# Graph layer with layer norm, mean of edges, perceptron and residual

A Trainium2 kernel in raw Bass, and a series of changes to it. Each change is traced through the code, then its result is given.

The kernel walks the nodes in tiles of 512 rows (`TILE = SUB * P`), the last tile shifted back so that it ends at row N. For each tile the sync queue loads node rows into `X[b]` and four windows of 128 edges into `ER[b]` and `DW[b]`; the window starts come from a search over `dst`, and when `flag_i` is nonzero three engines first build the means of all edges in DRAM. The vector engine makes statistics, one-hot matrices and all low halves but those of the edges, which GPSIMD makes; GPSIMD makes the scale and shift, the means and the residual input `XB[b]`; the scalar engine makes the activations and high halves. The tensor engine forms edge sums, transposes and both layers in PSUM, and the vector engine adds `XB[b]` into `O[b]`, which the sync queue stores. Buffers indexed by `b` alternate between even and odd tiles, and explicit semaphores counted per tile order all engines.

## The inputs

The reference program's inputs, by name, type and shape:

~~~text
x: float32 [50000, 256]
src: int32 [25000]
dst: int32 [25000]
edge_attr_64: float32 [25000, 64]
L0_gnn_W1: float32 [320, 512]
L0_gnn_b1: float32 [512]
L0_gnn_W2: float32 [512, 256]
L0_gnn_b2: float32 [256]
~~~

## The kernel

This version passes the check below.

~~~python
from contextlib import ExitStack
import concourse.bass as bass
from concourse import mybir
ALU = mybir.AluOpType
ACT = mybir.ActivationFunctionType
AX_X = mybir.AxisListType.X
F32 = mybir.dt.float32
F32R = mybir.dt.float32r
BF16 = mybir.dt.bfloat16
I32 = mybir.dt.int32
U32 = mybir.dt.uint32
P = 128
SUB = 4
TILE = SUB * P
EPS = 1e-5
def past(eng, sem, value):
    if not isinstance(value, int) or value > 0:
        eng.wait_ge(sem, value)
def build(nc, x, src, dst, edge_attr, w1, b1, w2, b2, out):
    N, D = x.shape
    E, DE = edge_attr.shape
    H = w1.shape[1]
    CD, CH = D // P, H // P
    assert w1.shape[0] == DE + D and w2.shape == (H, D) and 2 * DE == P and CD == 2 and CH == 4
    TILES = -(-N // TILE)
    LAST = N - TILE
    NEW = (TILES - 1) * TILE - LAST
    assert TILES % 2 == 0 and N % TILE
    EP, GR = 125, 10
    ER_ = E // EP
    GP = ER_ // GR
    assert EP * GP * GR == E
    KS = SUB + 1
    CAP = E - P
    SLOTS = E // EP
    NQ = 16
    BLOCKS = N // (EP * NQ)
    assert BLOCKS * EP * NQ == N
    with ExitStack() as ctx:
        def sb(name, shape, dt=F32):
            return ctx.enter_context(nc.sbuf_tensor(name, shape, dt))
        def ps(name, shape, dt=F32):
            return ctx.enter_context(nc.psum_tensor(name, shape, dt))
        def sem(name):
            return ctx.enter_context(nc.semaphore(name))
        ident = sb("ident", [P, P])
        iota_row = sb("iota_row", [P, P])
        part_id = sb("part_id", [P, 1])
        base = sb("base", [P, TILES, SUB])
        half = sb("half", [P, SUB])
        eps = sb("eps", [P, SUB])
        ones_bf = sb("ones_bf", [P, 1], BF16)
        ones_f = sb("ones_f", [P, 1])
        b2_row = sb("b2_row", [P, D])
        w1_raw = sb("w1_raw", [P, CD, H])
        wa_raw = sb("wa_raw", [P, H])
        b1_raw = sb("b1_raw", [P, H])
        w2_raw = sb("w2_raw", [P, CH, D])
        w1_hi = sb("w1_hi", [P, CD, H], F32R)
        w1_lo = sb("w1_lo", [P, CD, H], F32R)
        wa_hi = sb("wa_hi", [P, H], F32R)
        wb_lo = sb("wb_lo", [P, H], F32R)
        b1_hi = sb("b1_hi", [P, H], F32R)
        w2_hi = sb("w2_hi", [P, CH, D], F32R)
        w2_lo = sb("w2_lo", [P, CH, D], F32R)
        dst_a = sb("dst_a", [EP, ER_], I32)
        dst_b = sb("dst_b", [EP, ER_], I32)
        lasts = sb("lasts", [EP, GP])
        thresholds = sb("thresholds", [EP, KS, TILES])
        below = sb("below", [EP, GP, KS * TILES], BF16)
        falls = sb("falls", [EP, ER_])
        fall = sb("fall", [EP, 1])
        start_f = sb("start_f", [1, KS * TILES])
        start_i = sb("start_i", [1, KS * TILES], I32)
        end_f = sb("end_f", [1, SUB * TILES])
        reach = sb("reach", [1, SUB * TILES])
        longest = sb("longest", [1, 1])
        misfit = sb("misfit", [1, 1])
        flag_f = sb("flag_f", [1, 1])
        flag_i = sb("flag_i", [1, 1], I32)
        X = [sb(f"X{b}", [P, SUB, D]) for b in range(2)]
        XB = [sb(f"XB{b}", [P, SUB, D]) for b in range(2)]
        O = [sb(f"O{b}", [P, SUB, D]) for b in range(2)]
        HN = [sb(f"HN{b}", [P, SUB, D]) for b in range(2)]
        stats = [sb(f"stats{b}", [P, SUB, 6]) for b in range(2)]
        mv = [sb(f"mv{b}", [P, SUB, 2]) for b in range(2)]
        veps = [sb(f"veps{b}", [P, SUB]) for b in range(2)]
        negm = [sb(f"negm{b}", [P, SUB]) for b in range(2)]
        rstd = [sb(f"rstd{b}", [P, SUB]) for b in range(2)]
        shift = [sb(f"shift{b}", [P, SUB]) for b in range(2)]
        ER = [sb(f"ER{b}", [P, SUB, DE]) for b in range(2)]
        DW = [sb(f"DW{b}", [P, SUB], I32) for b in range(2)]
        rel = [sb(f"rel{b}", [P, SUB]) for b in range(2)]
        ES = [sb(f"ES{b}", [P, SUB, 2 * DE + 2], F32R) for b in range(2)]
        OH = [sb(f"OH{b}", [P, SUB, P], F32R) for b in range(2)]
        cnt = sb("cnt", [P, SUB])
        rcp = sb("rcp", [P, SUB])
        SS = sb("SS", [P, SUB, 2 * DE + 2])
        sums = sb("sums", [P, SUB, DE])
        AG = sb("AG", [P, SUB, 2, DE])
        HT_hi = sb("HT_hi", [P, CD, TILE], F32R)
        HT_lo = sb("HT_lo", [P, CD, TILE], F32R)
        QA = sb("QA", [P, TILE], F32R)
        QB = sb("QB", [P, TILE], F32R)
        H1_hi = sb("H1_hi", [P, CH, TILE], F32R)
        H1_lo = sb("H1_lo", [P, CH, TILE], F32R)
        g_dst = sb("g_dst", [EP, 1], I32)
        g_dstf = sb("g_dstf", [EP, 1])
        g_row = sb("g_row", [EP, EP])
        g_same = sb("g_same", [EP, EP])
        g_earlier = sb("g_earlier", [EP, EP])
        g_count = sb("g_count", [EP, 1])
        g_move = sb("g_move", [EP, 1])
        g_idx = sb("g_idx", [EP, 1], I32)
        g_edges = sb("g_edges", [EP, DE + 1])
        g_old = sb("g_old", [EP, DE + 1])
        g_new = sb("g_new", [EP, DE + 1])
        g_blk = sb("g_blk", [EP, NQ, DE + 1])
        g_cnt = sb("g_cnt", [EP, NQ, 1])
        g_rcp = sb("g_rcp", [EP, NQ, 1])
        g_mean = sb("g_mean", [EP, NQ, DE])
        g_ids = sb("g_ids", [EP, N // EP], I32)
        g_sums_dram = nc.dram_tensor("g_sums_dram", (N + EP, DE + 1), F32).ap()
        g_means_dram = nc.dram_tensor("g_means_dram", (N, DE), F32).ap()
        g_ids_dram = nc.dram_tensor("g_ids_dram", (N, 1), I32).ap()
        PH = [ps(f"PH{c}", [P, TILE]) for c in range(CD)]
        PA = ps("PA", [P, TILE])
        PS = ps("PS", [P, 2, 256])
        P1 = [ps(f"P1{i}", [P, TILE]) for i in range(2)]
        P2 = [ps(f"P2{i}", [P, 2, D]) for i in range(2)]
        s_const = sem("s_const")
        s_w = [sem(f"s_w{i}") for i in range(4)]
        s_zero = sem("s_zero")
        s_dst = sem("s_dst")
        s_whi = sem("s_whi")
        s_wlo = sem("s_wlo")
        s_below = sem("s_below")
        s_fall = sem("s_fall")
        s_found = sem("s_found")
        s_srch = sem("s_srch")
        s_start = sem("s_start")
        s_x = [sem(f"s_x{b}") for b in range(2)]
        s_win = [sem(f"s_win{b}") for b in range(2)]
        s_xb = sem("s_xb")
        s_stats = sem("s_stats")
        s_mv = sem("s_mv")
        s_pool = sem("s_pool")
        s_norm = sem("s_norm")
        s_ln = sem("s_ln")
        s_rel = sem("s_rel")
        s_ehi = sem("s_ehi")
        s_elo = sem("s_elo")
        s_oh = sem("s_oh")
        s_sum = sem("s_sum")
        s_sc = sem("s_sc")
        s_cnt = sem("s_cnt")
        s_rcp = sem("s_rcp")
        s_hl = sem("s_hl")
        s_agg = sem("s_agg")
        s_th = sem("s_th")
        s_ta = sem("s_ta")
        s_hhi = sem("s_hhi")
        s_hlo = sem("s_hlo")
        s_qhi = sem("s_qhi")
        s_qlo = sem("s_qlo")
        s_l1 = sem("s_l1")
        s_1hi = sem("s_1hi")
        s_1lo = sem("s_1lo")
        s_l2 = sem("s_l2")
        s_fin = sem("s_fin")
        s_out = [sem(f"s_out{b}") for b in range(2)]
        s_gz = sem("s_gz")
        s_gstep = sem("s_gstep")
        s_gclear = sem("s_gclear")
        s_gnum = sem("s_gnum")
        s_gin = sem("s_gin")
        s_gold = sem("s_gold")
        s_gv = sem("s_gv")
        s_gp = sem("s_gp")
        s_gput = sem("s_gput")
        s_gn = sem("s_gn")
        s_gnv = sem("s_gnv")
        s_gout = sem("s_gout")
        s_gid = sem("s_gid")
        s_gst = sem("s_gst")
        block = ctx.enter_context(nc.Block())
        @block.sync
        def _(sp):
            sp.wait_ge(s_zero, 1)
            sp.dma_start(dst_a[:], dst.rearrange("(p r) -> p r", p=EP)).then_inc(s_dst, 16)
            sp.dma_start(dst_b[0:EP - 1, :],
                         dst[1:1 + (EP - 1) * ER_].rearrange("(p r) -> p r", r=ER_)).then_inc(s_dst, 16)
            sp.dma_start(dst_b[EP - 1:EP, 0:ER_ - 1],
                         dst[1 + (EP - 1) * ER_:E].rearrange("(p r) -> p r", p=1)).then_inc(s_dst, 16)
            def load_x(t, b):
                past(sp, s_ln, SUB * (t - 1))
                past(sp, s_xb, t - 1)
                past(sp, s_elo, t - 1)
                past(sp, s_rel, t - 1)
                first = LAST if isinstance(t, int) and t == TILES - 1 else t * TILE
                rows = x[first:first + TILE, :] if isinstance(t, int) else x[bass.ds(first, TILE), :]
                sp.dma_start(X[b][:], rows.rearrange("(j p) d -> p j d", p=P)).then_inc(s_x[b], 16)
            flag = []
            def load_windows(t, b):
                where = [start_i[0:1, t + k * TILES:t + k * TILES + 1] if isinstance(t, int)
                         else start_i[0:1, bass.ds(t + k * TILES, 1)] for k in range(SUB)]
                with sp.If(flag[0] == 0):
                    for k in range(SUB):
                        s = sp.value_load(where[k], min_val=0, max_val=CAP)
                        sp.dma_start(ER[b][:, k, :], edge_attr[bass.ds(s, P), :]).then_inc(s_win[b], 16)
                        sp.dma_start(DW[b][:, k:k + 1],
                                     dst[bass.ds(s, P)].rearrange("(p o) -> p o", o=1)).then_inc(s_win[b], 16)
                with sp.Else():
                    for k in range(SUB):
                        s = sp.value_load(where[k], min_val=0, max_val=N - P)
                        sp.dma_start(ER[b][:, k, :], g_means_dram[bass.ds(s, P), :]).then_inc(s_win[b], 16)
                        sp.dma_start(DW[b][:, k:k + 1], g_ids_dram[bass.ds(s, P), :]).then_inc(s_win[b], 16)
            def store(t, b):
                sp.wait_ge(s_fin, 2 * t + 2)
                if isinstance(t, int) and t == TILES - 1:
                    j, p = NEW // P, NEW % P
                    rows = out[N - TILE + NEW:N - TILE + (j + 1) * P, :]
                    sp.dma_start(rows, O[b][p:P, j, :]).then_inc(s_out[b], 16)
                    sp.dma_start(out[N - TILE + (j + 1) * P:N, :].rearrange("(j p) d -> p j d", p=P),
                                 O[b][:, j + 1:SUB, :]).then_inc(s_out[b], 16)
                else:
                    rows = out[t * TILE:(t + 1) * TILE, :] if isinstance(t, int) else out[bass.ds(t * TILE, TILE), :]
                    sp.dma_start(rows.rearrange("(j p) d -> p j d", p=P), O[b][:]).then_inc(s_out[b], 16)
            load_x(0, 0)
            load_x(1, 1)
            sp.wait_ge(s_start, 1)
            flag.append(sp.value_load(flag_i[0:1, 0:1], min_val=0, max_val=1 << 20))
            with sp.If(flag[0] != 0):
                sp.wait_ge(s_gout, 16 * BLOCKS)
                sp.wait_ge(s_gid, 16)
                sp.wait_ge(s_gst, 1)
            load_windows(0, 0)
            load_windows(1, 1)
            load_x(2, 0)
            load_windows(2, 0)
            for t in range(2):
                load_x(t + 3, (t + 3) % 2)
                load_windows(t + 3, (t + 3) % 2)
                store(t, t % 2)
            with sp.Fori(1, TILES // 2 - 2) as i:
                for h in range(2):
                    load_x(2 * i + (h + 3), (h + 3) % 2)
                    load_windows(2 * i + (h + 3), (h + 3) % 2)
                    store(2 * i + h, h)
            for t in range(TILES - 4, TILES):
                if t + 3 < TILES:
                    load_x(t + 3, (t + 3) % 2)
                    load_windows(t + 3, (t + 3) % 2)
                store(t, t % 2)
            sp.wait_ge(s_out[0], 16 * (TILES // 2))
            sp.wait_ge(s_out[1], 16 * (TILES // 2 + 1))
        @block.gpsimd
        def _(pool):
            pool.memset(dst_b[:], 1 << 20).then_inc(s_zero, 1)
            pool.memset(b1_raw[:], 0.0).then_inc(s_zero, 1)
            pool.iota(thresholds[:], pattern=[[P, KS], [TILE, TILES]], base=0, channel_multiplier=0,
                      allow_small_or_imprecise_dtypes=True).then_inc(s_zero, 1)
            pool.wait_ge(s_zero, 3)
            pool.iota(thresholds[:, :, TILES - 1:TILES], pattern=[[P, KS], [0, 1]], base=LAST, channel_multiplier=0,
                      allow_small_or_imprecise_dtypes=True).then_inc(s_const, 1)
            pool.memset(ones_bf[:], 1.0).then_inc(s_const, 1)
            pool.memset(ones_f[:], 1.0).then_inc(s_const, 1)
            pool.iota(iota_row[:], pattern=[[1, P]], base=0, channel_multiplier=0,
                      allow_small_or_imprecise_dtypes=True).then_inc(s_const, 1)
            pool.iota(part_id[:], pattern=[[0, 1]], base=0, channel_multiplier=1,
                      allow_small_or_imprecise_dtypes=True).then_inc(s_const, 1)
            pool.memset(half[:], -0.5).then_inc(s_const, 1)
            pool.memset(eps[:], EPS).then_inc(s_const, 1)
            pool.iota(base[:], pattern=[[TILE, TILES], [P, SUB]], base=0, channel_multiplier=0,
                      allow_small_or_imprecise_dtypes=True).then_inc(s_const, 1)
            pool.wait_ge(s_const, 8)
            pool.iota(base[:, TILES - 1, :], pattern=[[P, SUB]], base=LAST, channel_multiplier=0,
                      allow_small_or_imprecise_dtypes=True).then_inc(s_const, 1)
            for b in range(2):
                pool.memset(ES[b][:, :, 2 * DE:].bitcast(F32), 1.0).then_inc(s_const, 1)
            pool.wait_ge(s_const, 11)
            pool.memset(QB[DE:P, :].bitcast(F32), 1.0).then_inc(s_const, 1)
            pool.wait_ge(s_const, 12)
            pool.memset(ident[:], 0.0).then_inc(s_const, 1)
            pool.wait_ge(s_const, 13)
            pool.affine_select(out=ident[:], in_=ident[:], compare_op=ALU.not_equal, fill=1.0, base=0,
                               pattern=[[-1, P]], channel_multiplier=1).then_inc(s_const, 1)
            def norm(t, b):
                pool.wait_ge(s_mv, SUB * t + SUB)
                past(pool, s_ln, SUB * (t - 1))
                pool.tensor_tensor(veps[b][:], mv[b][:, :, 1], eps[:], ALU.add).then_inc(s_pool, 1)
                pool.tensor_scalar(negm[b][:], mv[b][:, :, 0], -1.0, None, ALU.mult).then_inc(s_pool, 1)
                pool.wait_ge(s_pool, 3 * t + 2)
                pool.tensor_tensor(rstd[b][:], veps[b][:], half[:], ALU.pow).then_inc(s_pool, 1)
                pool.wait_ge(s_pool, 3 * t + 3)
                pool.tensor_tensor(shift[b][:], negm[b][:], rstd[b][:], ALU.mult).then_inc(s_norm, 1)
            def edges(t, b):
                pool.wait_ge(s_ehi, t + 1)
                pool.tensor_tensor(ES[b][:, :, DE:2 * DE], ER[b][:], ES[b][:, :, 0:DE],
                                   ALU.subtract).then_inc(s_elo, 1)
            def residual_in(t, b):
                past(pool, s_fin, 2 * (t - 1))
                pool.wait_ge(s_x[b], 16 * (t // 2 + 1) if isinstance(t, int) else 8 * t + (16 - 8 * b))
                pool.tensor_tensor(XB[b][:], X[b][:], b2_row[:].unsqueeze(1).to_broadcast([P, SUB, D]),
                                   ALU.add).then_inc(s_xb, 1)
            def means(t):
                pool.wait_ge(s_sc, 2 * t + 2)
                pool.tensor_tensor(sums[:], SS[:, :, 0:DE], SS[:, :, DE:2 * DE], ALU.add).then_inc(s_hl, 1)
                pool.wait_ge(s_hl, t + 1)
                pool.wait_ge(s_rcp, t + 1)
                past(pool, s_ta, t)
                pool.tensor_tensor(AG[:], sums[:].unsqueeze(2).to_broadcast([P, SUB, 2, DE]),
                                   rcp[:].unsqueeze(2).unsqueeze(3).to_broadcast([P, SUB, 2, DE]),
                                   ALU.mult).then_inc(s_agg, 1)
            pool.wait_ge(s_w[3], 48)
            pool.wait_ge(s_start, 1)
            flag = pool.value_load(flag_i[0:1, 0:1], min_val=0, max_val=1 << 20)
            with pool.If(flag != 0):
                zero = below[:, 0:GP // 2, :].rearrange("p a b -> p (a b)").bitcast(F32)
                width = zero.shape[1]
                pool.wait_ge(s_found, 1)
                pool.memset(zero, 0.0).then_inc(s_gz, 1)
                pool.wait_ge(s_gz, 1)
                flat = g_sums_dram.rearrange("n d -> (n d)")
                total = (N + EP) * (DE + 1)
                per = total // EP
                assert per * EP == total
                rows = flat.rearrange("(p r) -> p r", p=EP)
                pieces = [(a, min(a + width, per)) for a in range(0, per, width)]
                for a, z in pieces:
                    pool.dma_start(rows[:, a:z], zero[:, 0:z - a]).then_inc(s_gclear, 16)
                pool.iota(g_ids[:], pattern=[[1, N // EP]], base=0, channel_multiplier=N // EP).then_inc(s_gnum, 1)
                pool.wait_ge(s_gnum, 1)
                pool.dma_start(g_ids_dram.rearrange("(p r) o -> p (r o)", p=EP), g_ids[:]).then_inc(s_gid, 16)
                pool.memset(g_edges[:, DE:DE + 1], 1.0).then_inc(s_gz, 1)
                pool.wait_ge(s_gz, 2)
                pool.wait_ge(s_gclear, 16 * len(pieces))
                with pool.Fori(0, SLOTS) as i:
                    pool.dma_start(g_edges[:, 0:DE], edge_attr[bass.ds(i * EP, EP), :]).then_inc(s_gin, 16)
                    pool.dma_start(g_dst[:], dst[bass.ds(i * EP, EP)].rearrange("(p o) -> p o", o=1)).then_inc(s_gin, 16)
                    pool.wait_ge(s_gin, 32 * i + 32)
                    pool.sem_inc(s_gstep, 1)
                    pool.indirect_dma_start(g_old[:], None, g_sums_dram[:, :],
                                            bass.IndirectOffsetOnAxis(ap=g_dst[:].bitcast(U32), axis=0)).then_inc(s_gold, 16)
                    pool.wait_ge(s_gv, 9 * i + 9)
                    pool.sem_inc(s_gstep, 1)
                    pool.indirect_dma_start(g_sums_dram[:, :],
                                            bass.IndirectOffsetOnAxis(ap=g_idx[:].bitcast(U32), axis=0),
                                            g_new[:], None).then_inc(s_gput, 16)
                    pool.wait_ge(s_gput, 16 * i + 16)
                with pool.Fori(0, BLOCKS) as i:
                    pool.dma_start(g_blk[:], g_sums_dram[bass.ds(i * (EP * NQ), EP * NQ), :]
                                   .rearrange("(p q) d -> p q d", p=EP)).then_inc(s_gn, 16)
                    pool.wait_ge(s_gnv, 3 * i + 3)
                    pool.dma_start(g_means_dram[bass.ds(i * (EP * NQ), EP * NQ), :]
                                   .rearrange("(p q) d -> p q d", p=EP), g_mean[:]).then_inc(s_gout, 16)
                    pool.wait_ge(s_gout, 16 * i + 16)
            norm(0, 0)
            edges(0, 0)
            residual_in(0, 0)
            means(0)
            norm(1, 1)
            edges(1, 1)
            residual_in(1, 1)
            for t in range(2):
                means(t + 1)
                norm(t + 2, t % 2)
                edges(t + 2, t % 2)
                residual_in(t + 2, t % 2)
            with pool.Fori(1, TILES // 2 - 1) as i:
                for h in range(2):
                    means(2 * i + (h + 1))
                    norm(2 * i + (h + 2), h)
                    edges(2 * i + (h + 2), h)
                    residual_in(2 * i + (h + 2), h)
            means(TILES - 1)
        @block.scalar
        def _(act):
            act.dma_start(b2_row[:], b2.rearrange("(o d) -> o d", o=1).to_broadcast([P, D])).then_inc(s_w[3], 16)
            act.dma_start(w1_raw[:], w1[DE:DE + D, :].rearrange("(c p) h -> p c h", p=P)).then_inc(s_w[0], 16)
            for a in range(2):
                act.dma_start(wa_raw[a * DE:(a + 1) * DE, :], w1[0:DE, :]).then_inc(s_w[1], 16)
            act.wait_ge(s_zero, 3)
            for p in (64, 96):
                act.dma_start(b1_raw[p:p + 1, :], b1.rearrange("(o h) -> o h", o=1)).then_inc(s_w[2], 16)
            for a in range(2):
                act.dma_start(w2_raw[:, 2 * a:2 * a + 2, :],
                              w2[2 * a * P:2 * (a + 1) * P, :].rearrange("(c p) d -> p c d", p=P)).then_inc(s_w[3], 16)
            def layernorm(t, b):
                past(act, s_th, 2 * (t - 1))
                act.wait_ge(s_norm, t + 1)
                for j in range(SUB):
                    act.activation(HN[b][:, j, :], X[b][:, j, :], ACT.Relu, bias=shift[b][:, j:j + 1],
                                   scale=rstd[b][:, j:j + 1]).then_inc(s_ln, 1)
            def edges_high(t, b):
                act.wait_ge(s_win[b], 128 * (t // 2 + 1) if isinstance(t, int) else 64 * t + (128 - 64 * b))
                past(act, s_sum, 2 * (t - 1))
                act.activation(ES[b][:, :, 0:DE], ER[b][:], ACT.Copy).then_inc(s_ehi, 1)
            def transposed_high(t):
                past(act, s_l1, CH * t)
                for c in range(CD):
                    act.wait_ge(s_th, 2 * t + c + 1)
                    act.activation(HT_hi[:, c, :], PH[c][:], ACT.Copy).then_inc(s_hhi, 1)
                act.wait_ge(s_ta, t + 1)
                act.activation(QA[:], PA[:], ACT.Copy).then_inc(s_qhi, 1)
                act.activation(QB[0:DE, :], PA[0:DE, :], ACT.Copy).then_inc(s_qhi, 1)
            def sums_out(t, q):
                act.wait_ge(s_sum, 2 * t + q + 1)
                past(act, s_agg, t)
                act.activation(SS[:, 2 * q:2 * q + 2, :], PS[:, :, 0:2 * DE + 2], ACT.Copy).then_inc(s_sc, 1)
            def hidden_high(t, later=True):
                for m in range(CH):
                    act.wait_ge(s_l1, CH * t + m + 1)
                    if m == 0:
                        past(act, s_l2, 2 * t)
                    act.activation(H1_hi[:, m, :], P1[m % 2][:], ACT.Relu).then_inc(s_1hi, 1)
                    if m < 2 and later:
                        sums_out(t + 1, m)
            act.wait_ge(s_w[0], 16)
            act.activation(w1_hi[:], w1_raw[:], ACT.Copy).then_inc(s_whi, 1)
            act.wait_ge(s_w[1], 32)
            act.activation(wa_hi[:], wa_raw[:], ACT.Copy).then_inc(s_whi, 1)
            act.wait_ge(s_w[2], 32)
            act.activation(b1_hi[DE:P, :], b1_raw[DE:P, :], ACT.Copy).then_inc(s_whi, 1)
            act.activation(wb_lo[64:96, :], b1_raw[64:96, :], ACT.Copy).then_inc(s_whi, 1)
            act.wait_ge(s_w[3], 48)
            act.activation(w2_hi[:], w2_raw[:], ACT.Copy).then_inc(s_whi, 1)
            layernorm(0, 0)
            edges_high(0, 0)
            sums_out(0, 0)
            sums_out(0, 1)
            transposed_high(0)
            layernorm(1, 1)
            edges_high(1, 1)
            for t in range(2):
                hidden_high(t)
                transposed_high(t + 1)
                layernorm(t + 2, t % 2)
                edges_high(t + 2, t % 2)
            with act.Fori(1, TILES // 2 - 1) as i:
                for h in range(2):
                    hidden_high(2 * i + h)
                    transposed_high(2 * i + (h + 1))
                    layernorm(2 * i + (h + 2), h)
                    edges_high(2 * i + (h + 2), h)
            hidden_high(TILES - 2)
            transposed_high(TILES - 1)
            hidden_high(TILES - 1, later=False)
        @block.vector
        def _(dve):
            dve.wait_ge(s_dst, 48)
            dve.tensor_copy(lasts[:], dst_a[:].rearrange("p (g r) -> p g r", r=GR)[:, :, GR - 1]).then_inc(s_srch, 1)
            dve.tensor_tensor(falls[:], dst_a[:], dst_b[:], ALU.is_gt).then_inc(s_srch, 1)
            dve.wait_ge(s_srch, 2)
            dve.tensor_reduce(fall[:], falls[:], AX_X, ALU.max).then_inc(s_fall, 1)
            dve.wait_ge(s_const, 1)
            for g in range(GP):
                dve.tensor_scalar(below[:, g, :], thresholds[:].rearrange("p k t -> p (k t)"), lasts[:, g:g + 1],
                                  None, ALU.is_gt).then_inc(s_below, 1)
            found = PS[:].rearrange("p a b -> p (a b)")
            dve.wait_ge(s_found, 1)
            dve.tensor_scalar(start_f[:], found[0:1, 0:KS * TILES], float(GR), float(CAP), ALU.mult,
                              ALU.min).then_inc(s_srch, 1)
            dve.tensor_scalar(end_f[:], found[0:1, TILES:KS * TILES], float(GR), float(E - GR), ALU.mult,
                              ALU.min).then_inc(s_srch, 1)
            dve.wait_ge(s_srch, 4)
            dve.tensor_copy(start_i[:], start_f[:]).then_inc(s_srch, 1)
            dve.tensor_tensor(reach[:], end_f[:], start_f[:, 0:SUB * TILES], ALU.subtract).then_inc(s_srch, 1)
            dve.wait_ge(s_srch, 6)
            dve.tensor_reduce(longest[:], reach[:], AX_X, ALU.max).then_inc(s_srch, 1)
            dve.wait_ge(s_srch, 7)
            dve.tensor_scalar(misfit[:], longest[:], float(P - GR), None, ALU.is_gt).then_inc(s_srch, 1)
            dve.wait_ge(s_srch, 8)
            dve.tensor_tensor(flag_f[:], PA[0:1, 0:1], misfit[:], ALU.add).then_inc(s_srch, 1)
            dve.wait_ge(s_srch, 9)
            dve.tensor_copy(flag_i[:], flag_f[:]).then_inc(s_start, 1)
            dve.wait_ge(s_whi, 5)
            dve.tensor_tensor(w1_lo[:], w1_raw[:], w1_hi[:], ALU.subtract).then_inc(s_wlo, 1)
            dve.tensor_tensor(wb_lo[0:DE, :], wa_raw[0:DE, :], wa_hi[0:DE, :], ALU.subtract).then_inc(s_wlo, 1)
            dve.tensor_tensor(wb_lo[96:P, :], b1_raw[96:P, :], b1_hi[96:P, :], ALU.subtract).then_inc(s_wlo, 1)
            dve.tensor_tensor(w2_lo[:], w2_raw[:], w2_hi[:], ALU.subtract).then_inc(s_wlo, 1)
            dve.wait_ge(s_start, 1)
            flag = dve.value_load(flag_i[0:1, 0:1], min_val=0, max_val=1 << 20)
            with dve.If(flag != 0):
                dve.wait_ge(s_const, 9)
                dve.tensor_copy(start_i[:], thresholds[0:1].rearrange("p k t -> p (k t)")).then_inc(s_gst, 1)
                with dve.Fori(0, SLOTS) as i:
                    dve.wait_ge(s_gin, 32 * i + 32)
                    dve.tensor_copy(g_dstf[:], g_dst[:]).then_inc(s_gv, 1)
                    dve.wait_ge(s_gv, 9 * i + 1)
                    dve.tensor_scalar(g_row[:], iota_row[0:EP, 0:EP], 0.0, g_dstf[:], ALU.mult, ALU.add).then_inc(s_gv, 1)
                    dve.wait_ge(s_gp, 2 * i + 1)
                    dve.tensor_scalar(g_same[:], PA[0:EP, 0:EP], g_dstf[:], None, ALU.is_equal).then_inc(s_gv, 1)
                    dve.tensor_scalar(g_earlier[:], iota_row[0:EP, 0:EP], part_id[0:EP, :], None, ALU.is_lt).then_inc(s_gv, 1)
                    dve.wait_ge(s_gv, 9 * i + 4)
                    dve.tensor_tensor(g_earlier[:], g_earlier[:], g_same[:], ALU.mult).then_inc(s_gv, 1)
                    dve.wait_ge(s_gv, 9 * i + 5)
                    dve.tensor_reduce(g_count[:], g_earlier[:], AX_X, ALU.max).then_inc(s_gv, 1)
                    dve.scalar_tensor_tensor(out=g_move[:], in0=part_id[0:EP, :], scalar=float(N), in1=g_dstf[:],
                                             op0=ALU.add, op1=ALU.subtract).then_inc(s_gv, 1)
                    dve.wait_ge(s_gv, 9 * i + 7)
                    dve.scalar_tensor_tensor(out=g_idx[:], in0=g_move[:], scalar=g_count[:], in1=g_dstf[:],
                                             op0=ALU.mult, op1=ALU.add).then_inc(s_gv, 1)
                    dve.wait_ge(s_gold, 16 * i + 16)
                    dve.wait_ge(s_gp, 2 * i + 2)
                    dve.tensor_tensor(g_new[:], g_old[:], PS[0:EP, 0, 0:DE + 1], ALU.add).then_inc(s_gv, 1)
                with dve.Fori(0, BLOCKS) as i:
                    dve.wait_ge(s_gn, 16 * i + 16)
                    dve.tensor_scalar(g_cnt[:], g_blk[:, :, DE:DE + 1], 1.0, None, ALU.max).then_inc(s_gnv, 1)
                    dve.wait_ge(s_gnv, 3 * i + 1)
                    dve.reciprocal(g_rcp[:], g_cnt[:]).then_inc(s_gnv, 1)
                    dve.wait_ge(s_gnv, 3 * i + 2)
                    dve.tensor_tensor(g_mean[:], g_blk[:, :, 0:DE], g_rcp[:].to_broadcast([EP, NQ, DE]),
                                      ALU.mult).then_inc(s_gnv, 1)
            def stat(t, b, js):
                if js[0] == 0:
                    dve.wait_ge(s_x[b], 16 * (t // 2 + 1) if isinstance(t, int) else 8 * t + (16 - 8 * b))
                    past(dve, s_mv, SUB * (t - 1))
                for j in js:
                    dve.bn_stats(stats[b][:, j, :], X[b][:, j, :]).then_inc(s_stats, 1)
            def aggregate(t, b):
                past(dve, s_norm, t - 1)
                dve.wait_ge(s_stats, SUB * t + SUB)
                ends(t, b)
                for j in range(SUB):
                    dve.bn_aggr(mv[b][:, j, :], stats[b][:, j, :]).then_inc(s_mv, 1)
            def ends(t, b):
                dve.wait_ge(s_win[b], 128 * (t // 2 + 1) if isinstance(t, int) else 64 * t + (128 - 64 * b))
                first = base[:, t, :] if isinstance(t, int) else base[:, bass.ds(t, 1), :].rearrange("p o j -> p (o j)")
                dve.tensor_tensor(rel[b][:], DW[b][:], first, ALU.subtract).then_inc(s_rel, 1)
            def onehot(t, b):
                dve.wait_ge(s_rel, t + 1)
                past(dve, s_sum, 2 * (t - 1))
                for j in range(SUB):
                    dve.tensor_scalar(OH[b][:, j, :], iota_row[:], rel[b][:, j:j + 1], None,
                                      ALU.is_equal).then_inc(s_oh, 1)
            def counts(t):
                dve.wait_ge(s_sc, 2 * t + 2)
                past(dve, s_agg, t)
                dve.tensor_scalar(cnt[:], SS[:, :, 2 * DE], 1.0, None, ALU.max).then_inc(s_cnt, 1)
                dve.wait_ge(s_cnt, t + 1)
                dve.reciprocal(rcp[:], cnt[:]).then_inc(s_rcp, 1)
            def transposed_low(t):
                for c in range(CD):
                    dve.wait_ge(s_hhi, 2 * t + c + 1)
                    dve.tensor_tensor(HT_lo[:, c, :], PH[c][:], HT_hi[:, c, :], ALU.subtract).then_inc(s_hlo, 1)
                dve.wait_ge(s_qhi, 2 * t + 1)
                dve.tensor_tensor(QA[DE:P, :], PA[DE:P, :], QA[DE:P, :], ALU.subtract).then_inc(s_qlo, 1)
            def hidden_low(t, m):
                dve.wait_ge(s_1hi, CH * t + m + 1)
                dve.scalar_tensor_tensor(out=H1_lo[:, m, :], in0=P1[m % 2][:], scalar=0.0, in1=H1_hi[:, m, :],
                                         op0=ALU.max, op1=ALU.subtract).then_inc(s_1lo, 1)
            def residual(t, b, q):
                dve.wait_ge(s_l2, 2 * t + q + 1)
                if q == 0:
                    dve.wait_ge(s_xb, t + 1)
                    past(dve, s_out[b], 16 * (t // 2) if isinstance(t, int) else 8 * t - 8 * b)
                dve.tensor_tensor(O[b][:, 2 * q:2 * q + 2, :], P2[q][:], XB[b][:, 2 * q:2 * q + 2, :],
                                  ALU.add).then_inc(s_fin, 1)
            def prepare(t, b):
                stat(t, b, range(SUB))
                aggregate(t, b)
                onehot(t, b)
            def step(t, b, later=True, latest=True):
                hidden_low(t, 0)
                if latest:
                    stat(t + 2, b, (0, 1))
                hidden_low(t, 1)
                if latest:
                    stat(t + 2, b, (2, 3))
                if later:
                    counts(t + 1)
                hidden_low(t, 2)
                if latest:
                    aggregate(t + 2, b)
                hidden_low(t, 3)
                if later:
                    transposed_low(t + 1)
                if latest:
                    onehot(t + 2, b)
                residual(t, b, 0)
                residual(t, b, 1)
            dve.wait_ge(s_const, 9)
            prepare(0, 0)
            counts(0)
            transposed_low(0)
            prepare(1, 1)
            step(0, 0)
            step(1, 1)
            with dve.Fori(1, TILES // 2 - 1) as i:
                for h in range(2):
                    step(2 * i + h, h)
            step(TILES - 2, 0, latest=False)
            step(TILES - 1, 1, later=False, latest=False)
        @block.tensor
        def _(pe):
            found = PS[:].rearrange("p a b -> p (a b)")
            pe.wait_ge(s_const, 3)
            for g in range(GP):
                pe.wait_ge(s_below, g + 1)
                last = pe.matmul(found[0:1, 0:KS * TILES], ones_bf[0:EP, :], below[:, g, :], start=(g == 0),
                                 stop=(g == GP - 1))
                if g == 0:
                    pe.wait_ge(s_fall, 1)
                    pe.matmul(PA[0:1, 0:1], ones_f[0:EP, :], fall[:], start=True, stop=True)
            last.then_inc(s_found, 1)
            pe.wait_ge(s_const, 14)
            pe.wait_ge(s_start, 1)
            flag = pe.value_load(flag_i[0:1, 0:1], min_val=0, max_val=1 << 20)
            with pe.If(flag != 0):
                with pe.Fori(0, SLOTS) as i:
                    pe.wait_ge(s_gv, 9 * i + 2)
                    pe.transpose(PA[0:EP, 0:EP], g_row[:], ident[0:EP, 0:EP]).then_inc(s_gp, 1)
                    pe.wait_ge(s_gv, 9 * i + 3)
                    pe.matmul(PS[0:EP, 0, 0:DE + 1], g_same[:], g_edges[:], start=True, stop=True).then_inc(s_gp, 1)
            def edge_sums(t, b, q):
                if q == 0:
                    pe.wait_ge(s_oh, SUB * t + SUB)
                    pe.wait_ge(s_elo, t + 1)
                past(pe, s_sc, 2 * t + q)
                for j in range(2):
                    k = 2 * q + j
                    last = pe.matmul(PS[:, j, 0:2 * DE + 2], OH[b][:, k, :], ES[b][:, k, :], start=True, stop=True)
                last.then_inc(s_sum, 1)
            def transposes(t, b):
                pe.wait_ge(s_ln, SUB * t + SUB)
                past(pe, s_hlo, 2 * t)
                for c in range(CD):
                    for j in range(SUB):
                        last = pe.transpose(PH[c][:, j * P:(j + 1) * P], HN[b][:, j, c * P:(c + 1) * P], ident[:])
                    last.then_inc(s_th, 1)
                pe.wait_ge(s_agg, t + 1)
                past(pe, s_qhi, 2 * t)
                past(pe, s_qlo, t)
                for j in range(SUB):
                    last = pe.transpose(PA[:, j * P:(j + 1) * P], AG[:, j, :, :].rearrange("p a d -> p (a d)"), ident[:])
                last.then_inc(s_ta, 1)
            def layer1(t, m):
                if m == 0:
                    pe.wait_ge(s_hlo, 2 * t + 2)
                    pe.wait_ge(s_qlo, t + 1)
                    pe.wait_ge(s_qhi, 2 * t + 2)
                past(pe, s_1lo, CH * t + m - 1)
                cols = slice(m * P, (m + 1) * P)
                terms = []
                for c in range(CD):
                    terms += [(w1_hi[:, c, cols], HT_hi[:, c, :]), (w1_hi[:, c, cols], HT_lo[:, c, :]),
                              (w1_lo[:, c, cols], HT_hi[:, c, :])]
                terms += [(wa_hi[:, cols], QA[:]), (wb_lo[:, cols], QB[:])]
                for n, (w, a) in enumerate(terms):
                    last = pe.matmul(P1[m % 2][:], w, a, start=(n == 0), stop=(n == len(terms) - 1))
                last.then_inc(s_l1, 1)
            def layer2(t):
                for j in range(SUB):
                    q = j // 2
                    if j % 2 == 0:
                        past(pe, s_fin, 2 * t + q - 1)
                    rows = slice(j * P, (j + 1) * P)
                    for m in range(CH):
                        if j == 0:
                            pe.wait_ge(s_1lo, CH * t + m + 1)
                        for n, (a, w) in enumerate(((H1_hi, w2_hi), (H1_hi, w2_lo), (H1_lo, w2_hi))):
                            last = pe.matmul(P2[q][:, j % 2, :], a[:, m, rows], w[:, m, :],
                                             start=(m == 0 and n == 0), stop=(m == CH - 1 and n == 2))
                    if j % 2 == 1:
                        last.then_inc(s_l2, 1)
            def step(t, b, later=True):
                layer1(t, 0)
                if later:
                    edge_sums(t + 1, 1 - b, 0)
                layer1(t, 1)
                if later:
                    edge_sums(t + 1, 1 - b, 1)
                layer1(t, 2)
                layer1(t, 3)
                if later:
                    transposes(t + 1, 1 - b)
                layer2(t)
            edge_sums(0, 0, 0)
            edge_sums(0, 0, 1)
            transposes(0, 0)
            pe.wait_ge(s_wlo, 4)
            step(0, 0)
            step(1, 1)
            with pe.Fori(1, TILES // 2 - 1) as i:
                for h in range(2):
                    step(2 * i + h, h)
            step(TILES - 2, 0)
            step(TILES - 1, 1, later=False)
_INS = ["x", "src", "dst", "edge_attr_64", "L0_gnn_W1", "L0_gnn_b1", "L0_gnn_W2", "L0_gnn_b2"]
def kernel(**inputs):
    import numpy as _np
    import concourse.bacc as _bacc
    from concourse import mybir as _mybir
    from concourse.bass_utils import run_bass_kernel_spmd as _run
    nc = _bacc.Bacc("TRN2", target_bir_lowering=False, num_devices=1)
    arrays, args = {}, []
    for name in _INS:
        a = _np.ascontiguousarray(inputs[name])
        arrays[f"in_{name}_dram"] = a
        args.append(nc.dram_tensor(f"in_{name}_dram", a.shape, _mybir.dt.from_np(a.dtype), kind="ExternalInput").ap())
    shape = arrays["in_x_dram"].shape
    args.append(nc.dram_tensor("out_0_dram", shape, _mybir.dt.float32, kind="ExternalOutput").ap())
    build(nc, *args)
    r = _run(nc, [arrays], core_ids=[0])
    return r.results[0]["out_0_dram"]
~~~

## The check

Each version is built for the chip and then run in the instruction-level simulator with its race detector on. The run must end, and the outputs must be finite and agree with the reference within bounds. A version can fail by a data race (a PSUM bank conflict among them), a semaphore race, a deadlock, NaN or inf, wrong values, a read of memory that it has not written, or a refusal by the build. The simulator fills memory that was never written with NaN and refuses most reads of bytes that still belong to an earlier tile.

## Change 1, to the kernel above

~~~diff
--- before.py
+++ after.py
@@ -328,13 +328,12 @@
                 rows = flat.rearrange("(p r) -> p r", p=EP)
                 pieces = [(a, min(a + width, per)) for a in range(0, per, width)]
                 for a, z in pieces:
-                    pool.dma_start(rows[:, a:z], zero[:, 0:z - a]).then_inc(s_gclear, 16)
-                pool.iota(g_ids[:], pattern=[[1, N // EP]], base=0, channel_multiplier=N // EP).then_inc(s_gnum, 1)
-                pool.wait_ge(s_gnum, 1)
-                pool.dma_start(g_ids_dram.rearrange("(p r) o -> p (r o)", p=EP), g_ids[:]).then_inc(s_gid, 16)
+                    pool.dma_start(rows[:, a:z], zero[:, 0:z - a]).then_inc(s_gz, 16)
+                pool.iota(g_ids[:], pattern=[[1, N // EP]], base=0, channel_multiplier=N // EP).then_inc(s_gid, 1)
+                pool.wait_ge(s_gid, 1)
+                pool.dma_start(g_ids_dram.rearrange("(p r) o -> p (r o)", p=EP), g_ids[:]).then_inc(s_gid, 15 + 1)
                 pool.memset(g_edges[:, DE:DE + 1], 1.0).then_inc(s_gz, 1)
-                pool.wait_ge(s_gz, 2)
-                pool.wait_ge(s_gclear, 16 * len(pieces))
+                pool.wait_ge(s_gz, 2 + 16 * len(pieces))
                 with pool.Fori(0, SLOTS) as i:
                     pool.dma_start(g_edges[:, 0:DE], edge_attr[bass.ds(i * EP, EP), :]).then_inc(s_gin, 16)
                     pool.dma_start(g_dst[:], dst[bass.ds(i * EP, EP)].rearrange("(p o) -> p o", o=1)).then_inc(s_gin, 16)
~~~

The clearing DMAs of `g_sums_dram` now count on `s_gz` and the iota of `g_ids` on `s_gid`, and one wait on `s_gz` replaces two. Two things are to be checked: whether `s_gz` reaches `2 + 16 * len(pieces)` only when every clearing DMA and both memsets are finished, and whether the sync engine's `wait_ge(s_gid, 16)` passes only when the write of `g_ids_dram` has wholly landed.

`pool.memset(zero, 0.0)` adds 1 to `s_gz`, and at `pool.wait_ge(s_gz, 1)` no other increment has been issued. Each clearing DMA then adds 16, and the memset of `g_edges` adds 1. No other line touches `s_gz`, so all increments together make 1 + 16 * len(pieces) + 1. That is exactly the awaited number, and it is not reached while any one of them is missing.

On `s_gid` the iota adds 1, which alone can meet `pool.wait_ge(s_gid, 1)`, and the DMA adds `15 + 1`. The sum is 17, so 16 can be read with one of the DMA's sixteen increments missing. The sync engine, however, first executes `sp.wait_ge(s_gout, 16 * BLOCKS)`, the full count of DMAs that GPSIMD issues after the one of `g_ids`. The Trainium skill's page "DMA: Bandwidth & Descriptors" states that on this software path all 16 DMA engines post an increment for every transfer, and that it lands only after every earlier write of its engine. The full `s_gout` therefore covers every share of `g_ids_dram` before a window is loaded.

Verdict: it passes the check.

Result: the version passed the check.

## Change 2, on top of change 1

~~~diff
--- before.py
+++ after.py
@@ -109,6 +109,7 @@
         g_row = sb("g_row", [EP, EP])
         g_same = sb("g_same", [EP, EP])
         g_earlier = sb("g_earlier", [EP, EP])
+        g_step = sb("g_step", [P, 1])
         g_count = sb("g_count", [EP, 1])
         g_move = sb("g_move", [EP, 1])
         g_idx = sb("g_idx", [EP, 1], I32)
@@ -170,9 +171,6 @@
         s_fin = sem("s_fin")
         s_out = [sem(f"s_out{b}") for b in range(2)]
         s_gz = sem("s_gz")
-        s_gstep = sem("s_gstep")
-        s_gclear = sem("s_gclear")
-        s_gnum = sem("s_gnum")
         s_gin = sem("s_gin")
         s_gold = sem("s_gold")
         s_gv = sem("s_gv")
@@ -286,6 +284,10 @@
             pool.affine_select(out=ident[:], in_=ident[:], compare_op=ALU.not_equal, fill=1.0, base=0,
                                pattern=[[-1, P]], channel_multiplier=1).then_inc(s_const, 1)
             def norm(t, b):
+                past(pool, s_fin, 2 * (t - 1))
+                pool.wait_ge(s_x[b], 16 * (t // 2 + 1) if isinstance(t, int) else 8 * t + (16 - 8 * b))
+                pool.tensor_tensor(XB[b][:], X[b][:], b2_row[:].unsqueeze(1).to_broadcast([P, SUB, D]),
+                                   ALU.add).then_inc(s_xb, 1)
                 pool.wait_ge(s_mv, SUB * t + SUB)
                 past(pool, s_ln, SUB * (t - 1))
                 pool.tensor_tensor(veps[b][:], mv[b][:, :, 1], eps[:], ALU.add).then_inc(s_pool, 1)
@@ -298,11 +300,6 @@
                 pool.wait_ge(s_ehi, t + 1)
                 pool.tensor_tensor(ES[b][:, :, DE:2 * DE], ER[b][:], ES[b][:, :, 0:DE],
                                    ALU.subtract).then_inc(s_elo, 1)
-            def residual_in(t, b):
-                past(pool, s_fin, 2 * (t - 1))
-                pool.wait_ge(s_x[b], 16 * (t // 2 + 1) if isinstance(t, int) else 8 * t + (16 - 8 * b))
-                pool.tensor_tensor(XB[b][:], X[b][:], b2_row[:].unsqueeze(1).to_broadcast([P, SUB, D]),
-                                   ALU.add).then_inc(s_xb, 1)
             def means(t):
                 pool.wait_ge(s_sc, 2 * t + 2)
                 pool.tensor_tensor(sums[:], SS[:, :, 0:DE], SS[:, :, DE:2 * DE], ALU.add).then_inc(s_hl, 1)
@@ -338,11 +335,11 @@
                     pool.dma_start(g_edges[:, 0:DE], edge_attr[bass.ds(i * EP, EP), :]).then_inc(s_gin, 16)
                     pool.dma_start(g_dst[:], dst[bass.ds(i * EP, EP)].rearrange("(p o) -> p o", o=1)).then_inc(s_gin, 16)
                     pool.wait_ge(s_gin, 32 * i + 32)
-                    pool.sem_inc(s_gstep, 1)
+                    pool.tensor_tensor(g_step[:], ones_f[:], ones_f[:], ALU.add)
                     pool.indirect_dma_start(g_old[:], None, g_sums_dram[:, :],
                                             bass.IndirectOffsetOnAxis(ap=g_dst[:].bitcast(U32), axis=0)).then_inc(s_gold, 16)
                     pool.wait_ge(s_gv, 9 * i + 9)
-                    pool.sem_inc(s_gstep, 1)
+                    pool.tensor_tensor(g_step[:], ones_f[:], ones_f[:], ALU.add)
                     pool.indirect_dma_start(g_sums_dram[:, :],
                                             bass.IndirectOffsetOnAxis(ap=g_idx[:].bitcast(U32), axis=0),
                                             g_new[:], None).then_inc(s_gput, 16)
@@ -356,22 +353,18 @@
                     pool.wait_ge(s_gout, 16 * i + 16)
             norm(0, 0)
             edges(0, 0)
-            residual_in(0, 0)
             means(0)
             norm(1, 1)
             edges(1, 1)
-            residual_in(1, 1)
             for t in range(2):
                 means(t + 1)
                 norm(t + 2, t % 2)
                 edges(t + 2, t % 2)
-                residual_in(t + 2, t % 2)
             with pool.Fori(1, TILES // 2 - 1) as i:
                 for h in range(2):
                     means(2 * i + (h + 1))
                     norm(2 * i + (h + 2), h)
                     edges(2 * i + (h + 2), h)
-                    residual_in(2 * i + (h + 2), h)
             means(TILES - 1)
         @block.scalar
         def _(act):
~~~

The body of `residual_in` moves to the head of `norm`, and two writes of a new buffer `g_step` replace the `s_gstep` increments; three semaphores go. Two things are to be checked: whether the wait on `s_fin` at the head of `norm` can always be met by work that does not itself wait for that `norm`, and whether the uncounted writes of `g_step` are ordered against each other.

For tile T the head of `norm` waits for `s_fin` at 2 * (T - 1), both halves of `residual` of tile T - 2; for T of 0 and 1 `past` emits nothing. In the vector `step` that residual follows `aggregate` of tile T, which waits for `s_norm` at T - 1 and for loads whose counts on `s_ln`, `s_xb`, `s_elo` and `s_rel` concern tile T - 2. On the tensor engine `layer2` of T - 2 follows `edge_sums` and `transposes` of T - 1, fed by `edges` and `means` of T - 1, which GPSIMD issues before this `norm`. The scalar engine's `transposed_high` of T - 1 precedes `layernorm` of T. No path leads back, and `s_xb` still gains one per tile.

Both writes of `g_step` cover 128 partitions, and no line reads them. By the Trainium skill's page "GPSIMD Engine Reference", core k serves sixteen fixed partitions of an instruction and starts the next after its own share. Each core thus likely takes its own two writes in turn, but no wait orders them; both stand in the branch that runs only when `flag_i` is nonzero. `s_gstep` was only incremented, and the other two removed semaphores had no use left.

Verdict: it passes the check.

Result: the version passed the check.

## Change 3, to the kernel above

~~~diff
--- before.py
+++ after.py
@@ -474,6 +474,9 @@
             dve.tensor_tensor(flag_f[:], PA[0:1, 0:1], misfit[:], ALU.add).then_inc(s_srch, 1)
             dve.wait_ge(s_srch, 9)
             dve.tensor_copy(flag_i[:], flag_f[:]).then_inc(s_start, 1)
+            def low(out_, in_, high):
+                return dve.scalar_tensor_tensor(out=out_, in0=in_, scalar=1.0, in1=high, op0=ALU.mult,
+                                                op1=ALU.subtract)
             dve.wait_ge(s_whi, 5)
             dve.tensor_tensor(w1_lo[:], w1_raw[:], w1_hi[:], ALU.subtract).then_inc(s_wlo, 1)
             dve.tensor_tensor(wb_lo[0:DE, :], wa_raw[0:DE, :], wa_hi[0:DE, :], ALU.subtract).then_inc(s_wlo, 1)
@@ -482,7 +485,7 @@
             dve.wait_ge(s_start, 1)
             flag = dve.value_load(flag_i[0:1, 0:1], min_val=0, max_val=1 << 20)
             with dve.If(flag != 0):
-                dve.wait_ge(s_const, 9)
+                dve.wait_ge(s_const, 8)
                 dve.tensor_copy(start_i[:], thresholds[0:1].rearrange("p k t -> p (k t)")).then_inc(s_gst, 1)
                 with dve.Fori(0, SLOTS) as i:
                     dve.wait_ge(s_gin, 32 * i + 32)
~~~

The vector engine's wait on `s_const` inside the flag branch drops from nine to eight, and a helper `low` is defined but not called. Two things are to be checked: whether a count of eight implies that `thresholds`, `iota_row` and `part_id` are completely written, and whether every vector read of `base` still comes after a wait that covers its last iota.

GPSIMD issues eight instructions that add 1 each to `s_const`: the last column of `thresholds`, `ones_bf`, `ones_f`, `iota_row`, `part_id`, `half`, `eps` and the full iota of `base`. Then stands `pool.wait_ge(s_const, 8)`, so the ninth increment is not issued until all eight have arrived. A count of eight therefore means exactly these eight are complete. The first iota of `thresholds` is older still: `pool.wait_ge(s_zero, 3)` precedes the first of the eight. The branch's `start_i`, `g_row` and `g_earlier` lines thus read finished constants.

`base` is read by the vector engine only in `ends`, which `aggregate` calls from `prepare` and `step`. All of these stand after `dve.wait_ge(s_const, 9)` in front of `prepare(0, 0)`, and no line of the branch reads `base`. The ninth issued instruction is the iota of `base[:, TILES - 1, :]`; the `ES` memsets follow. Each Q7 core takes its instructions in order and an instruction completes when all eight cores are done, so nine covers that iota. `low` is never called and emits nothing.

Verdict: it passes the check.

Result: the version passed the check.

## Change 4, to the kernel above

~~~diff
--- before.py
+++ after.py
@@ -357,7 +357,6 @@
                     pool.wait_ge(s_gout, 16 * i + 16)
             norm(0, 0)
             edges(0, 0)
-            residual_in(0, 0)
             means(0)
             norm(1, 1)
             edges(1, 1)
~~~

The call `residual_in(0, 0)` is removed from the GPSIMD prologue, and the other calls of `residual_in` stay. Two things are to be checked: whether `XB[0]` holds tile 0's residual input when `residual(0, 0, 0)` reads it, and whether `s_xb` still reaches every count that `residual` and `load_x` wait for.

`residual_in` is the only writer of `XB[b]`. The first call left is `residual_in(1, 1)`, which fills `XB[1]`; the next for buffer 0 is that of tile 2 in `for t in range(2)`. It opens with `past(pool, s_fin, 2 * (t - 1))`, a count of two, and the first two increments of `s_fin` come from `residual(0, 0, 0)` and `residual(0, 0, 1)`. Every write of `XB[0]` therefore comes after both reads of tile 0. The guard `dve.wait_ge(s_xb, t + 1)` asks for 1 and is met by `residual_in(1, 1)`, although that call wrote the other buffer. The addition into `O[0]` then reads `XB[0]`, which nothing has written.

The remaining calls raise `s_xb` to TILES - 1. `load_x` asks for at most TILES - 2, which is reached, but `residual` of the last tile asks for TILES, a second fault that would leave the vector engine waiting. The read of `XB[0]` is met first: it belongs to tile 0, and `load_x(2, 0)`, needed before it, asks of `s_xb` no more than 1.

Verdict: it reads memory that it has not written, or goes out of bounds.

Result: the version read memory that it had not written, or went out of bounds.

~~~text
RuntimeError: Attempt to read data for sbuf tensor XB0 (id: 43) accessed memory that's uninitialized
~~~

## Change 5, on top of change 2

~~~diff
--- before.py
+++ after.py
@@ -335,11 +335,9 @@
                     pool.dma_start(g_edges[:, 0:DE], edge_attr[bass.ds(i * EP, EP), :]).then_inc(s_gin, 16)
                     pool.dma_start(g_dst[:], dst[bass.ds(i * EP, EP)].rearrange("(p o) -> p o", o=1)).then_inc(s_gin, 16)
                     pool.wait_ge(s_gin, 32 * i + 32)
-                    pool.tensor_tensor(g_step[:], ones_f[:], ones_f[:], ALU.add)
                     pool.indirect_dma_start(g_old[:], None, g_sums_dram[:, :],
                                             bass.IndirectOffsetOnAxis(ap=g_dst[:].bitcast(U32), axis=0)).then_inc(s_gold, 16)
                     pool.wait_ge(s_gv, 9 * i + 9)
-                    pool.tensor_tensor(g_step[:], ones_f[:], ones_f[:], ALU.add)
                     pool.indirect_dma_start(g_sums_dram[:, :],
                                             bass.IndirectOffsetOnAxis(ap=g_idx[:].bitcast(U32), axis=0),
                                             g_new[:], None).then_inc(s_gput, 16)
@@ -466,6 +464,9 @@
             dve.tensor_tensor(flag_f[:], PA[0:1, 0:1], misfit[:], ALU.add).then_inc(s_srch, 1)
             dve.wait_ge(s_srch, 9)
             dve.tensor_copy(flag_i[:], flag_f[:]).then_inc(s_start, 1)
+            def low(out_, in_, high):
+                return dve.scalar_tensor_tensor(out=out_, in0=in_, scalar=1.0, in1=high, op0=ALU.mult,
+                                                op1=ALU.subtract)
             dve.wait_ge(s_whi, 5)
             dve.tensor_tensor(w1_lo[:], w1_raw[:], w1_hi[:], ALU.subtract).then_inc(s_wlo, 1)
             dve.tensor_tensor(wb_lo[0:DE, :], wa_raw[0:DE, :], wa_hi[0:DE, :], ALU.subtract).then_inc(s_wlo, 1)
@@ -474,7 +475,7 @@
             dve.wait_ge(s_start, 1)
             flag = dve.value_load(flag_i[0:1, 0:1], min_val=0, max_val=1 << 20)
             with dve.If(flag != 0):
-                dve.wait_ge(s_const, 9)
+                dve.wait_ge(s_const, 8)
                 dve.tensor_copy(start_i[:], thresholds[0:1].rearrange("p k t -> p (k t)")).then_inc(s_gst, 1)
                 with dve.Fori(0, SLOTS) as i:
                     dve.wait_ge(s_gin, 32 * i + 32)
@@ -680,19 +681,19 @@
             step(TILES - 2, 0)
             step(TILES - 1, 1, later=False)
 _INS = ["x", "src", "dst", "edge_attr_64", "L0_gnn_W1", "L0_gnn_b1", "L0_gnn_W2", "L0_gnn_b2"]
+def make(shapes):
+    import concourse.bacc as _bacc
+    from concourse import mybir as _mybir
+    nc = _bacc.Bacc("TRN2", target_bir_lowering=False, num_devices=1)
+    args = [nc.dram_tensor(f"in_{name}_dram", shape, _mybir.dt.from_np(dtype), kind="ExternalInput").ap()
+            for name, (shape, dtype) in zip(_INS, shapes)]
+    args.append(nc.dram_tensor("out_0_dram", shapes[0][0], _mybir.dt.float32, kind="ExternalOutput").ap())
+    build(nc, *args)
+    return nc
 def kernel(**inputs):
     import numpy as _np
-    import concourse.bacc as _bacc
-    from concourse import mybir as _mybir
     from concourse.bass_utils import run_bass_kernel_spmd as _run
-    nc = _bacc.Bacc("TRN2", target_bir_lowering=False, num_devices=1)
-    arrays, args = {}, []
-    for name in _INS:
-        a = _np.ascontiguousarray(inputs[name])
-        arrays[f"in_{name}_dram"] = a
-        args.append(nc.dram_tensor(f"in_{name}_dram", a.shape, _mybir.dt.from_np(a.dtype), kind="ExternalInput").ap())
-    shape = arrays["in_x_dram"].shape
-    args.append(nc.dram_tensor("out_0_dram", shape, _mybir.dt.float32, kind="ExternalOutput").ap())
-    build(nc, *args)
+    arrays = {f"in_{name}_dram": _np.ascontiguousarray(inputs[name]) for name in _INS}
+    nc = make([(a.shape, a.dtype) for a in arrays.values()])
     r = _run(nc, [arrays], core_ids=[0])
     return r.results[0]["out_0_dram"]
~~~

The two `g_step` writes before the indirect DMAs are removed, the vector engine's branch waits for eight on `s_const`, and building moves into `make`. Two things are to be checked: whether each indirect DMA reads its offsets in `g_dst` or `g_idx` only after the wait directly before it, and whether a count of eight covers `thresholds`, `iota_row` and `part_id`.

In each trip two DMAs add 16 each to `s_gin`, and `pool.wait_ge(s_gin, 32 * i + 32)` is the full count of all issued so far, so `g_dst` has landed when the gather is issued. The vector engine adds nine to `s_gv` per trip: the eighth from the line that writes `g_idx`, the ninth from `g_new`. `pool.wait_ge(s_gv, 9 * i + 9)` thus covers the scatter's offsets and data. Such waits hold the issuing sequencer before a DMA is dispatched. No line reads `g_step`, and its writes incremented nothing.

`pool.wait_ge(s_const, 8)` stands behind exactly eight instructions that add 1 each, among them the last column of `thresholds`, `iota_row` and `part_id`. The ninth is issued only after it, so eight means all of these are complete; the first iota of `thresholds` lies before `pool.wait_ge(s_zero, 3)`. `base` is read only after the unchanged wait for nine before `prepare(0, 0)`. `make` keeps the names and order of `_INS`, the arrays' shapes and dtypes and the output shape of `x`; `low` emits nothing.

Verdict: it passes the check.

Result: the version passed the check.
